# A change to a kernel

A Trainium2 kernel in raw Bass. Each change is traced through the code before it is run; then its result is given, and at the end why.

## The inputs

From the reference program:

~~~python
kernel_name = 'mk_macaron_d4_jaxref_r8_e379b7'
~~~

The reference program's inputs, by name, type and shape:

~~~text
L0_attn_x: float32 [16, 256, 128]
L0_attn_w_qkv: float32 [384, 128]
L0_attn_w_out: float32 [128, 128]
L0_ffn_Wg: float32 [128, 8]
L0_ffn_bg: float32 [8]
L0_ffn_We: float32 [8, 128, 128]
L0_ffn_be: float32 [8, 128]
L1_attn_wq: float32 [128, 128]
L1_attn_bq: float32 [128]
L1_attn_wk: float32 [128, 128]
L1_attn_bk: float32 [128]
L1_attn_wv: float32 [128, 128]
L1_attn_bv: float32 [128]
L1_attn_wo: float32 [128, 128]
L1_attn_bo: float32 [128]
L1_ffn_router_w: float32 [128, 16]
L1_ffn_router_b: float32 [16]
L1_ffn_w_gate: float32 [16, 128, 176]
L1_ffn_w_up: float32 [16, 128, 176]
L1_ffn_w_down: float32 [16, 176, 128]
L1_ffn_sw_gate: float32 [128, 176]
L1_ffn_sw_up: float32 [128, 176]
L1_ffn_sw_down: float32 [176, 128]
L2_attn_Wq: float32 [8, 128, 128]
L2_attn_bq: float32 [8, 128]
L2_attn_Wk: float32 [8, 128, 128]
L2_attn_bk: float32 [8, 128]
L2_attn_Wv: float32 [8, 128, 128]
L2_attn_bv: float32 [8, 128]
L2_attn_Wo: float32 [8, 128, 128]
L2_attn_bo: float32 [8, 128]
L2_attn_g1: float32 [8, 128]
L2_attn_be1: float32 [8, 128]
L2_attn_g2: float32 [8, 128]
L2_attn_be2: float32 [8, 128]
L2_attn_W1: float32 [8, 128, 512]
L2_attn_c1: float32 [8, 512]
L2_attn_W2: float32 [8, 512, 128]
L2_attn_c2: float32 [8, 128]
L2_attn_gf: float32 [128]
L2_attn_bef: float32 [128]
L2_ffn_gate_w: float32 [8, 128]
L2_ffn_gate_b: float32 [8]
L2_ffn_w1: float32 [8, 128, 176]
L2_ffn_b1: float32 [8, 176]
L2_ffn_w3: float32 [8, 128, 176]
L2_ffn_b3: float32 [8, 176]
L2_ffn_w2: float32 [8, 176, 128]
L2_ffn_b2: float32 [8, 128]
L2_ffn_sw1: float32 [128, 176]
L2_ffn_sb1: float32 [176]
L2_ffn_sw3: float32 [128, 176]
L2_ffn_sb3: float32 [176]
L2_ffn_sw2: float32 [176, 128]
L2_ffn_sb2: float32 [128]
L3_attn_Wqkv: float32 [384, 128]
L3_attn_Wout: float32 [128, 128]
L3_ffn_weight: float32 [128, 128]
L3_ffn_bias: float32 [128]
~~~

## The kernel

This version passes the check below. Parts that the changes do not touch are left out, as marked.

~~~python
import concourse.bass as bass
from concourse import mybir
from concourse.alu_op_type import AluOpType as ALU
import numpy as np
F32 = mybir.dt.float32
BF16 = mybir.dt.bfloat16
U32 = mybir.dt.uint32
ACT = mybir.ActivationFunctionType
AX = mybir.AxisListType
P = 128
B, S, D = 16, 256, 128
N = B * S
TPC = 4
CH = TPC * P
NCHUNK = N // CH
G = 2
H, HD = 16, 8
LN_EPS = 1e-5
class Mark:
    def __init__(self, lane, n, before=False):
        self.lane, self.n, self.before = lane, n, before
class Lane:
    def __init__(self, prog, name, eng, unit=1, primed=True):
        self.prog, self.name, self.eng, self.unit, self.primed = prog, name, eng, unit, primed
        self.sem = prog.nc.alloc_semaphore(f"{name}_steps")
        self.n = 0
        self.base = 0
        self.waited = {}
    def done(self, ins):
        ins.then_inc(self.sem, self.unit)
        self.n += 1
        return Mark(self, self.n)
    def need(self, *marks, apart=False):
        for m in marks:
            if m is None:
                continue
            seen = self.waited.get(m.lane.name)
            key = (0 if m.before else 1, m.n)
            if seen is not None and seen >= key:
                continue
            self.waited[m.lane.name] = key
            self.eng.wait_ge(m.lane.sem, m.lane.value(m))
            if apart:
                self.eng.sem_inc(self.prog.apart, 1)
    def value(self, m):
        if self.prog.index is None:
            return self.base + self.unit * m.n
        per = self.prog.steps[self.prog.loop_name].get(self.name, 0)
        assert self.primed or not m.before
        return self.base + self.unit * (self.prog.index * per + (m.n if m.before or not self.primed else per + m.n))
class Program:
    def __init__(self, nc, known):
        self.nc = nc
        self.first_build = known is None
        self.steps, self.tags = ({}, {}) if known is None else known
        self.T = Lane(self, "tensor", nc.tensor)
        self.V = Lane(self, "vector", nc.vector)
        self.A = Lane(self, "scalar", nc.scalar)
        self.G = Lane(self, "gpsimd", nc.gpsimd)
        self.S = Lane(self, "sync", nc.sync)
        self.lanes = [self.T, self.V, self.A, self.G]
        self.apart = nc.alloc_semaphore("waits_apart")
        self.index = None
        self.loop_name = None
    def dma_lane(self, name, eng):
        lane = Lane(self, name, eng, 16, primed=eng is not self.nc.gpsimd)
        self.lanes.append(lane)
        return lane
    def start_section(self):
        self.nc.all_engine_barrier()
        for lane in self.lanes:
            if lane.primed:
                lane.eng.sem_clear(lane.sem)
            lane.n = 0
            lane.waited = {}
        self.S.waited = {}
        self.nc.all_engine_barrier()
    def loop(self, name, count, body):
# ... lines 79 to 82 left out
        if count == 1:
            body(0)
        else:
# ... lines 86 to 89 left out
            with self.nc.Fori(0, count) as i:
# ... lines 91 to 93 left out
        for lane in self.lanes:
            if self.first_build:
                self.steps[name][lane.name] = lane.n
            assert self.steps[name][lane.name] == lane.n
            if lane.unit > 1 and lane.n:
                total = lane.unit * lane.n * (count if count == 1 or not lane.primed else count + 1)
                lane.eng.wait_ge(lane.sem, lane.base + total)
                if not lane.primed:
                    lane.base += total
    def tag(self, name, mark):
        self.tags[(self.loop_name, name)] = (mark.lane.name, mark.n)
        return mark
    def before(self, name):
        lane, n = self.tags.get((self.loop_name, name), ("vector", 0))
# ... lines 108 to 119 stand in the diff
        turn += 1
        if next(program, live) is live:
            live.remove(entry)
        else:
            entry[:3] = clock + pace[min(phase, len(pace) - 1)], turn, phase + 1
class Chip:
    def __init__(self, nc, prog, x_dram, out_dram):
        self.nc, self.prog = nc, prog
        self.T, self.V, self.A, self.G, self.S = prog.T, prog.V, prog.A, prog.G, prog.S
        self.buffers = {}
        self.x = self.sb("x", [P, N // P * D])
        self.bank = [[nc.alloc_psum_tensor(f"bank{g}{k}", [P, CH], F32) for k in range(4)] for g in range(G)]
        self.s_load = nc.alloc_semaphore("loads")
        self.s_store = nc.alloc_semaphore("stores")
        self.loads = 0
        self.last = {}
    def sb(self, name, shape, dtype=F32):
        if name not in self.buffers:
            self.buffers[name] = (self.nc.alloc_sbuf_tensor(name, shape, dtype), list(shape), dtype)
        t, s, d = self.buffers[name]
        assert s == list(shape) and d == dtype, name
        return t
    def quarter(self, g, j):
        return self.sb(f"heads{g}", [P, 4 * CH])[:, j * CH:(j + 1) * CH]
    def load(self, name, dram, dtype=F32):
        t = self.sb(name, list(dram.shape), dtype)
        self.nc.sync.dma_start(t[:, :], dram).then_inc(self.s_load, 16)
        self.loads += 1
        return t
    def latest(self, name):
        return self.last.get(name) or self.prog.before(name)
    def keep(self, name, mark):
        self.last[name] = self.prog.tag(name, mark)
        return mark
    def chunk(self, n):
        return self.x[:, bass.ts(n, TPC * D)]
    def free(self, g):
# ... lines 157 to 166 stand in the diff
def tiles(ap, inner=P):
    return ap.rearrange("p (t d) -> p t d", d=inner)
def load_chunk(c, ci, g, last):
    xc = c.sb(f"xc{g}", [P, CH])
# ... lines 171 to 197 stand in the diff
    return xn, m
def transpose_chunk(c, g, src, ready, bank, name="xnT", scale=None, bias=None):
    T, A, nc = c.T, c.A, c.nc
    dst = c.sb(f"{name}{g}", [P, CH])
    T.need(ready)
    for t in range(TPC):
        m = T.done(nc.tensor.transpose(bank[:, tile(t)], src[:, tile(t)], c.ident[:, :]))
    A.need(m)
    m = A.done(nc.scalar.activation(dst[:, :], bank[:, :], ACT.Identity,
                                    scale=1.0 if scale is None else scale, bias=0.0 if bias is None else bias))
    return dst, m
def router(c, g, xnT, xnT_ready, bank, n_experts, w_router, logit_bias=None, choice_bias=None):
    T, V, A, nc, E = c.T, c.V, c.A, c.nc, n_experts
# ... lines 211 to 213 left out
    wide = lambda ap: ap[:, :].unsqueeze(2).broadcast_to([P, TPC, E])
# ... lines 215 to 219 left out
    for t in range(TPC):
        m = T.done(nc.tensor.matmul(bank[:, t * E:t * E + E], xnT[:, tile(t)], w_router, start=True, stop=True))
    yield
    V.need(m)
    if logit_bias is not None:
        m = V.done(nc.vector.tensor_tensor(by_tile(logits[:, :]), by_tile(bank[:, 0:W]),
                                           logit_bias.unsqueeze(1).broadcast_to([P, TPC, E]), ALU.add))
# ... lines 227 to 234 left out
    m = A.done(nc.scalar.activation(probs[:, :], logits[:, :], ACT.Exp))
    yield
    V.need(m)
    m = V.done(nc.vector.tensor_reduce(row_sum[:, :], by_tile(probs[:, :]), AX.X, ALU.add))
    V.need(m)
    m = V.done(nc.vector.reciprocal(row_sum[:, :], row_sum[:, :]))
    V.need(m)
    m = V.done(nc.vector.tensor_tensor(by_tile(probs[:, :]), by_tile(probs[:, :]), wide(row_sum), ALU.mult))
    ranked = probs
    if choice_bias is not None:
        V.need(m)
        ranked = choice
        m = V.done(nc.vector.tensor_tensor(by_tile(choice[:, :]), by_tile(probs[:, :]),
                                           choice_bias.unsqueeze(1).broadcast_to([P, TPC, E]), ALU.add))
    V.need(m, apart=True)
    for t in range(TPC):
        m = V.done(nc.vector.max(top[:, t * 8:t * 8 + 8], ranked[:, t * E:t * E + E]))
    V.need(m, apart=True)
# ... lines 253 to 258 left out
    for k, hot in enumerate((hot0, hot1)):
        nth = indexf[:, :].rearrange("p (t k) -> p t k", k=8)[:, :, k:k + 1].broadcast_to([P, TPC, E])
        m = V.done(nc.vector.tensor_tensor(by_tile(hot[:, :]), c.expert_ids[:, 0:E].unsqueeze(1).broadcast_to([P, TPC, E]),
                                           nth, ALU.is_equal))
    V.need(m)
    m = V.done(nc.vector.tensor_tensor(hot0[:, :], hot0[:, :], hot1[:, :], ALU.add))
    yield
    return probs, hot0, m
def normalised_weights(c, g, E, probs, chosen, m, eps):
    V, nc = c.V, c.nc
# ... lines 269 to 271 left out
    m = V.done(nc.vector.tensor_tensor(probs[:, :], probs[:, :], chosen[:, :], ALU.mult))
    V.need(m)
    m = V.done(nc.vector.tensor_reduce(row_sum[:, :], by_tile(probs[:, :]), AX.X, ALU.add))
    V.need(m)
    if eps:
        m = V.done(nc.vector.tensor_scalar(row_sum[:, :], row_sum[:, :], eps, None, ALU.add))
        V.need(m)
    m = V.done(nc.vector.reciprocal(row_sum[:, :], row_sum[:, :]))
    V.need(m)
    m = V.done(nc.vector.tensor_tensor(by_tile(probs[:, :]), by_tile(probs[:, :]),
                                       row_sum[:, :].unsqueeze(2).broadcast_to([P, TPC, E]), ALU.mult))
    return m
E0 = 8
def linear_experts(c, ci, g):
    T, V, A, nc = c.T, c.V, c.A, c.nc
    bank = c.bank[g]
    xc, m = load_chunk(c, ci, g, [c.free(g)])
    yield
    xn, m = yield from layer_norm(c, g, xc, m)
    xnT, xnT_ready = transpose_chunk(c, g, xn, m, bank[0])
    yield
    probs, chosen, m = yield from router(c, g, xnT, xnT_ready, bank[1], E0, c.w["L0_Wg"][:, :],
# ... lines 294 to 298 left out
    for t in range(TPC):
        m = T.done(nc.tensor.transpose(bank[1][0:E0, tile(t)], probs[:, t * E0:t * E0 + E0], c.ident[:, :]))
# ... lines 301 to 312 left out
    free = [None] * 4
    turn = {}
    for pair in range(TPC // 2):
        for half in range(2):
            made = {}
            for t in (2 * pair, 2 * pair + 1):
                k = (2 * half + t) % 4
                T.need(free[k])
                made[t] = T.done(nc.tensor.matmul(bank[k][:, :], xnT[:, tile(t)],
                                                  c.w["L0_WeT"][:, half * 512:half * 512 + 512],
                                                  start=True, stop=True))
            yield
            for e in range(4):
                for t in (2 * pair, 2 * pair + 1):
                    k = (2 * half + t) % 4
                    V.need(made[t], turn.get(t))
                    col = t * E0 + half * 4 + e
# ... lines 330 to 339 left out
SCALE = HD ** -0.5
BPC = CH // S
QT = S // P
KV = 2 * P + 1
def project_heads(c, g, xnT, ready, w, name, free=None):
    T, V, nc, bank = c.T, c.V, c.nc, c.bank[g]
    out = c.sb(f"{name}{g}", [P, CH])
    swapped = c.sb(f"swapped{g}", [P, CH])
# ... lines 348 to 355 left out
    free = V.done(nc.vector.tensor_tensor(by_batch(swapped[:, :]), by_batch(bank[1][:, :]), table(1), ALU.mult))
# ... lines 357 to 359 left out
def split_rows(c, g, src, ready):
    Gp, nc = c.G, c.nc
    out = c.sb(f"kv{g}", [P, TPC * KV])
    def split(t, free):
        part = out[:, t % 2 * CH:(t % 2 + 1) * CH]
# ... lines 365 to 369 left out
def softmax_attention(c, ci, g, weights, mask, whole_batch):
    T, V, A, nc = c.T, c.V, c.A, c.nc
    bank = c.bank[g]
    w_q, w_k, w_v, w_o = weights
    xc, m = load_chunk(c, ci, g, [c.free(g)])
    yield
    xn, m = yield from layer_norm(c, g, xc, m)
    xnT, xnT_ready = transpose_chunk(c, g, xn, m, bank[0])
    yield
    q, q_ready, free = yield from project_heads(c, g, xnT, [xnT_ready], w_q, "q")
    k, k_ready, free = yield from project_heads(c, g, xnT, [free], w_k, "k", q_ready)
    k_heads = c.sb(f"heads{g}", [P, 4 * CH])
    A.need(k_ready)
    for j in range(4):
        k_ready = A.done(nc.scalar.activation(k_heads[:, j * CH:(j + 1) * CH], k[:, :], ACT.Copy,
                                              scale=c.w["every_fourth"][:, j:j + 1]))
# ... lines 386 to 394 left out
    exps, expsT = c.sb(f"exps{g}", [P, 4 * S]), c.sb(f"expsT{g}", [P, 4 * S])
# ... lines 396 to 405 left out
    def score(u):
# ... lines 407 to 424 left out
        for a in range(n):
            cols = slice(a * nk * P, (a + 1) * nk * P)
            expd[u] = A.done(nc.scalar.activation(
                exps[:, s * CH + cols.start:s * CH + cols.stop], bank[s][:, cols], ACT.Exp,
                bias=row_max[:, 4 * s + a:4 * s + a + 1], scale=SCALE, accum_out=row_sum[:, 4 * s + a:4 * s + a + 1]))
# ... lines 430 to 440 left out
    def turn(u):
# ... lines 442 to 446 left out
        eng, copy = (A, nc.scalar.copy) if nk > 1 else (V, nc.vector.tensor_copy)
# ... lines 448 to 480 left out
def add_projection(c, ci, g, xc, attT, ready, w_o, bias=None):
    T, V, nc, bank = c.T, c.V, c.nc, c.bank[g]
# ... lines 483 to 501 left out
VW = HD + 1
def feature_map(c, g, bank, ready, bias, neg_bias, bias1, out, tmp):
    A, V, nc = c.A, c.V, c.nc
# ... lines 505 to 509 left out
    return V.done(nc.vector.scalar_tensor_tensor(out=out[:, :], in0=bank[:, :], scalar=bias1, in1=tmp[:, :],
                                                 op0=ALU.add, op1=ALU.max))
def linear_attention(c, ci, g):
    T, V, A, nc = c.T, c.V, c.A, c.nc
    bank = c.bank[g]
    w, cols = c.w["L1_wqkvo"], c.w["L1_cols"]
    xc, m = load_chunk(c, ci, g, [c.free(g)])
    yield
    xn, m = yield from layer_norm(c, g, xc, m)
    xnT, m = transpose_chunk(c, g, xn, m, bank[0])
    yield
    T.need(m)
    q, k, tmp, tmp2 = (c.sb(f"{n}{g}", [P, CH]) for n in ("q", "k", "swapped", "att"))
    v = c.sb(f"values{g}", [P, TPC * H * VW])
    mq = T.done(nc.tensor.matmul(bank[1][:, :], w[:, 0:P], xnT[:, :], start=True, stop=True))
    mk = T.done(nc.tensor.matmul(bank[2][:, :], w[:, P:2 * P], xnT[:, :], start=True, stop=True))
# ... lines 526 to 528 left out
    q_ready = feature_map(c, g, bank[1], mq, cols[:, 0:1], cols[:, 1:2], cols[:, 2:3], q, tmp)
    k_ready = feature_map(c, g, bank[2], mk, cols[:, 3:4], cols[:, 4:5], cols[:, 5:6], k, tmp2)
# ... lines 531 to 539 left out
    for j in range(4):
        qz_ready = A.done(nc.scalar.activation(q_heads[:, j * CH:(j + 1) * CH], q[:, :], ACT.Copy,
                                               scale=c.w["every_fourth"][:, j:j + 1]))
    q_heads = q_heads[:, :].rearrange("p (j n) -> p j n", j=4)
    k_tok, state = c.sb(f"k_tok{g}", [P, BPC * P]), c.sb(f"state{g}", [P, BPC * H * VW])
# ... lines 545 to 558 left out
    att = c.sb(f"att{g}", [P, CH])
    expsT = c.sb(f"expsT{g}", [P, 4 * S])
    den = c.sb(f"inverse{g}", [P, H])
# ... lines 562 to 580 left out
    def weigh_values(u):
# ... lines 582 to 594 left out
        if r == 3:
            sums = bank[2][:, 0:H * VW].rearrange("p (h e) -> p h e", e=VW)
# ... lines 597 to 615 left out
    V, nc, cols = c.V, c.nc, c.w["L1_cols"]
# ... lines 617 to 620 left out
def more_layouts(f, rows):
    half = HD // 2
# ... lines 623 to 638 left out
    col = lambda v: v.reshape(-1, 1)
# ... lines 640 to 653 left out
F = 176
E1, CAPACITY = 16, 640
E2 = 8
def spread_weights(c, g, E, weights, m, bank):
    T, V, A, nc = c.T, c.V, c.A, c.nc
    K = 3 * (E + 1)
# ... lines 660 to 667 left out
    src = weights
    for k in range(3):
        m = V.done(nc.vector.tensor_copy(p4[:, :, k, 0:E], by_tile(src[:, :])))
        V.need(m)
        if k < 2:
            m = V.done(nc.vector.tensor_tensor(by_tile(rest[:, :]), by_tile(src[:, :]), p4[:, :, k, 0:E], ALU.subtract))
            V.need(m)
            src = rest
    yield
    T.need(m, apart=True)
# ... lines 678 to 681 left out
    ready = A.done(nc.scalar.copy(partsT[:, :], bank_bf[0:K, 0:CH]))
    full = c.sb(f"parts_f32_{g}", [K, CH])
    return partsT, full, A.done(nc.scalar.copy(full[:, :], bank_bf[0:K, 0:CH]))
def experts(c, g, E, xnT, partsT, ready, full, hidden, bias):
    T, V, A, nc, bank = c.T, c.V, c.A, c.nc, c.bank[g]
    w = c.w[f"ffn{E}"]
    rows = -(-(E + 1) * F // P)
# ... lines 689 to 696 left out
    read = None
    used = [None, None]
    pending = None
    def down_project(r, m):
        T.need(m)
        for t in range(TPC):
            used[r % 2] = T.done(nc.tensor.matmul(bank[3][:, tile(t)], hids[r % 2][:, tile(t)], down[:, tile(r)],
                                                  start=(r == 0 and t == 0 and not bias), stop=(r == rows - 1),
                                                  skip_group_check=True))
    for r in range(rows):
# ... lines 707 to 716 left out
        read = V.done(nc.vector.tensor_tensor(hid[:, :], act[:, :], bank[2][:, :], ALU.mult))
# ... lines 718 to 722 left out
    A, V, nc = c.A, c.V, c.nc
# ... lines 724 to 732 left out
def product_experts(c, ci, g):
    V, nc = c.V, c.nc
    xc, m = load_chunk(c, ci, g, [c.free(g)])
    yield
    xn, m = yield from layer_norm(c, g, xc, m)
    xnT, ready = transpose_chunk(c, g, xn, m, c.bank[g][0])
# ... lines 739 to 752 left out
HALF = CAPACITY // 2
# ... lines 754 to 756 left out
EXPERTS_WIDTH = max(4 * GATED_WIDTH + G * 4 * CAPACITY, N + 2 * 2100)
def prepare_routing(c):
    nc, V, prog = c.nc, c.V, c.prog
    c.bins = nc.dram_tensor("bins", (SPARE + G * 2 * TPC * P, D), F32, kind="Internal").ap()
# ... lines 761 to 765 left out
    nc.sync.dma_start(c.bins[0:SPARE, :].rearrange("(t p) d -> p t d", p=P),
                      zero[:, :].unsqueeze(1).broadcast_to([P, SPARE // P, D])).then_inc(zeroed, 16)
# ... lines 768 to 773 left out
def count_earlier(c, g, chosen, m, counts, bank):
    T, V, nc, W = c.T, c.V, c.nc, TPC * E1
# ... lines 776 to 781 left out
    T.done(nc.tensor.matmul(bank[:, 0:W], c.w["earlier"][:, :], chosen_bf[:, :], start=True, stop=False,
                            skip_group_check=True))
# ... lines 784 to 795 left out
def choose_rows(c, g, probs, chosen, counts, m):
    V, nc, K = c.V, c.nc, 2 * TPC
# ... lines 798 to 816 left out
    V.done(nc.vector.scalar_tensor_tensor(out=weight, in0=weight, scalar=0.5, in1=within[:, :],
                                          op0=ALU.mult, op1=ALU.mult))
    expert = c.sb(f"indexf{g}", [P, TPC * 8])[:, :].rearrange("p (t k) -> p k t", k=8)[:, 0:2, :]
    for rows in (result_row, place[:, :]):
        rows = rows.rearrange("p (k t) -> p k t", k=2)
# ... lines 822 to 834 left out
    T, V, A, nc, bank = c.T, c.V, c.A, c.nc, c.bank[g]
    T.need(*ready)
    for part, (at, rows) in enumerate(((0, P), (P, F - P))):
# ... lines 838 to 846 left out
def down(c, w, hidden, out, t, first=True):
    T, nc = c.T, c.nc
    T.done(nc.tensor.matmul(out, hidden[0][:, tile(t)], w[:, 2 * F:2 * F + P], start=True, stop=False,
                            skip_group_check=True))
    return T.done(nc.tensor.matmul(out, hidden[1][0:F - P, tile(t)], w[0:F - P, 2 * F + P:2 * F + 2 * P],
                                   start=False, stop=True, skip_group_check=True))
def route_tokens(c, ci, g):
    T, V, Gp, nc, bank = c.T, c.V, c.G, c.nc, c.bank[g]
    xc, m = load_chunk(c, ci, g, [c.free(g)])
    yield
    xn, m = yield from layer_norm(c, g, xc, m)
    xnT, ready = transpose_chunk(c, g, xn, m, bank[0])
# ... lines 859 to 862 left out
    m2 = yield from count_earlier(c, g, chosen, m, counts, bank[2])
# ... lines 864 to 867 left out
    V.need(m, apart=True)
    V.done(nc.vector.tensor_copy(c.routes[:, bass.ts(ci, 4 * TPC)], route[:, :]))
    Gp.need(m, apart=True)
# ... lines 871 to 876 left out
    hidden = [c.quarter(g, k) for k in range(2)]
# ... lines 878 to 890 left out
def expert_buffers(c):
    place, at = c.sb("experts", [P, EXPERTS_WIDTH]), [0]
# ... lines 893 to 898 left out
def fetch_weights(c, n, expert):
    w = expert_buffers(c)[0][n]
    src = c.d["dram_experts"][bass.ds(expert, 1), :, :].rearrange("a p n -> (a p) n")
    return c.keep(f"weights{n}", c.weights_in[n].done(c.nc.sync.dma_start(w, src)))
def fetch_bin(c, g, expert):
    src = c.bins[bass.ds(expert * CAPACITY, CAPACITY), :].rearrange("(t p) d -> p t d", p=P)
    return c.keep(f"bin{g}", c.bin_in[g].done(c.nc.sync.dma_start(tiles(expert_buffers(c)[1][g]), src)))
def run_expert(c, expert, g, n):
    T, V, A, S, nc, bank = c.T, c.V, c.A, c.S, c.nc, c.bank[g]
    weights, bins, binsT, hidden = expert_buffers(c)
    w, rows, rowsT, hidden = weights[n], bins[g], binsT[g], hidden[g]
    T.need(c.latest(f"bin{g}"), c.latest(f"read2_{g}"), c.latest(f"read3_{g}"))
    for t in range(BT):
        to = bank[3][:, tile(t)] if t < 4 else bank[2][:, 0:P]
        m = T.done(nc.tensor.transpose(to, rows[:, tile(t)], c.ident[:, :]))
    S.need(m, apart=True)
# ... lines 915 to 919 left out
    ready = [m, c.latest(f"weights{n}")]
    for h in range(2):
        part = slice(h * HALF, (h + 1) * HALF)
        m = yield from gate_and_up(c, g, w, rowsT[:, part], HALF, [x[:, part] for x in hidden], ready, None)
        ready = [m]
# ... lines 925 to 929 left out
    S.need(m, apart=True)
# ... lines 931 to 934 left out
    m2 = A.done(nc.scalar.copy(rowsT[:, 0:CH], bank[3][:, :]))
    c.keep(f"read2_{g}", m1)
    c.keep(f"read3_{g}", m2)
    S.need(m1, m2, apart=True)
# ... lines 939 to 941 left out
def gather_results(c, ci, g):
    V, Gp, nc = c.V, c.G, c.nc
    K = 2 * TPC
    route, rows = c.sb(f"route{g}", [P, 2 * K]), c.sb(f"bin_row{g}", [P, K], U32)
    V.need(c.free(g), apart=True)
# ... lines 947 to 949 left out
    xc, _ = load_chunk(c, ci, g, [])
    result = [c.sb(f"{name}{g}", [P, CH]) for name in ("q", "k")]
    Gp.need(m, apart=True)
# ... lines 953 to 963 left out
    for t in range(TPC):
        m = V.done(nc.vector.scalar_tensor_tensor(out=result[0][:, tile(t)], in0=result[1][:, tile(t)],
                                                  scalar=route[:, TPC + t:TPC + t + 1],
                                                  in1=result[0][:, tile(t)], op0=ALU.mult, op1=ALU.add))
    V.need(m)
    m = V.done(nc.vector.tensor_tensor(c.chunk(ci), result[0][:, :], xc[:, :], ALU.add))
    c.finish(g, m)
    yield
def routed_experts_stage(c, name):
    prog = c.prog
    c.routes = c.sb("routes", [P, NCHUNK * 4 * TPC])
    prog.start_section()
    c.V.done(c.nc.vector.memset(c.sb("expert_counts", [P, E1])[:, :], 0.0))
    run_chunks(c, name, route_tokens, SCHEDULE["route"])
    def first_loads(_):
        for n in range(2 * G):
            fetch_weights(c, n, n)
        for g in range(G):
            fetch_bin(c, g, g)
    prog.loop(name + "_first_loads", 1, first_loads)
    def four_experts(i):
        c.last = {}
        side_by_side([run_expert(c, i * (2 * G) + n, n % G, n) for n in range(2 * G)], *SCHEDULE["expert"])
    prog.loop(name + "_experts", E1 // (2 * G), four_experts)
    run_chunks(c, name + "_gather", gather_results, SCHEDULE["gather"])
BLOCK = 32
FP6_MAX = 7.5
def quantise(c, name, src, m, n, free):
    V, nc = c.V, c.nc
    W, nb = n * P, n * P // BLOCK
    dst, magic = c.sb(f"{name}", [P, W]), c.sb(f"{name}_magic" if n == 1 else name.replace("att", "q"), [P, W])
    scale = c.sb(f"{name}_scale", [P, nb])
    blocks = lambda ap: ap.rearrange("p (b k) -> p b k", k=BLOCK)
    spread = scale[:, :].unsqueeze(2).broadcast_to([P, nb, BLOCK])
    V.need(m, free)
    m = V.done(nc.vector.tensor_reduce(scale[:, :], blocks(src[:, :]), AX.X, ALU.max, apply_absolute_value=True))
    V.need(m)
    m = V.done(nc.vector.tensor_scalar(scale[:, :], scale[:, :], 1.0 / FP6_MAX, 1e-30, ALU.mult, ALU.max))
    inverse = c.sb(f"{name}_inverse", [P, nb])
    V.need(m)
    m = V.done(nc.vector.reciprocal(inverse[:, :], scale[:, :]))
    V.need(m)
    m = V.done(nc.vector.tensor_tensor(blocks(dst[:, :]), blocks(src[:, :]),
                                       inverse[:, :].unsqueeze(2).broadcast_to([P, nb, BLOCK]), ALU.mult))
# ... lines 1008 to 1012 left out
    m = V.done(nc.vector.tensor_scalar(magic[:, :], magic[:, :], 1.0, 1.5 * 2.0 ** 20, ALU.max, ALU.mult))
    V.need(m)
    m = V.done(nc.vector.tensor_tensor(dst[:, :], dst[:, :], magic[:, :], ALU.add))
# ... lines 1016 to 1019 left out
    m = V.done(nc.vector.tensor_tensor(blocks(dst[:, :]), blocks(dst[:, :]), spread, ALU.mult))
    return dst, m
def setup_quantised_linear(c):
    T, A, nc = c.T, c.A, c.nc
    steps = quantise(c, "weight_q", c.w["L3_weight"], None, 1, None)
    while True:
# ... lines 1026 to 1032 left out
    m = T.done(nc.tensor.transpose(c.bank[0][0][:, 0:P], dst[:, :], c.ident[:, :]))
    A.need(m)
    A.done(nc.scalar.copy(c.weight_qT[:, :], c.bank[0][0][:, 0:P]))
def quantised_linear(c, ci, g):
    T, V, nc, bank = c.T, c.V, c.nc, c.bank[g]
    xc, m = load_chunk(c, ci, g, [c.free(g)])
    yield
    xn, m = yield from layer_norm(c, g, xc, m)
    xq, m = yield from quantise(c, f"att{g}", xn, m, TPC, None)
# ... lines 1042 to 1048 left out
    m = V.done(nc.vector.tensor_tensor(tiles(xn[:, :]), tiles(bank[1][:, :]),
                                       c.w["L3_bias"][:, :].unsqueeze(1).broadcast_to([P, TPC, D]), ALU.add))
    V.need(m)
    m = V.done(nc.vector.scalar_tensor_tensor(out=c.chunk(ci), in0=xn[:, :], scalar=0.5, in1=xc[:, :],
                                              op0=ALU.mult, op1=ALU.add))
    c.finish(g, m)
    yield
SETUPS.update(ffn3a=setup_quantised_linear, ffn3b=setup_quantised_linear)
def expert_layouts(f, rows):
    def chunks(gate, up, down, E):
        n = -(-(E + 1) * F // P)
        pad = n * P - (E + 1) * F
        g, u = (np.pad(np.concatenate(list(a), 1), ((0, 0), (0, pad))).reshape(D, n, P) for a in (gate, up))
        dn = np.pad(np.concatenate(list(down), 0), ((0, pad), (0, 0))).reshape(n, P, D).transpose(1, 0, 2)
        return np.concatenate([np.stack([g, u], 2).reshape(D, -1), dn.reshape(P, -1)], 1)
    def gated(gate, up, down):
        rest = np.pad(down[P:], ((0, 2 * P - F), (0, 0)))
        return np.concatenate([gate, up, down[:P], rest], 1)
# ... lines 1067 to 1070 left out
    def biases(a, shared):
        n = -(-(E2 + 1) * F // P)
        v = np.concatenate([a.reshape(-1), shared])
        return np.pad(v, (0, n * P - v.size)).reshape(n, P).T
    cat = lambda experts, shared: list(experts) + [shared]
    b2 = np.concatenate([f["L2_ffn_b2"], f["L2_ffn_sb2"][None]], 0)
    out = {
        "L1_router": f["L1_ffn_router_w"], "L1_router_b": rows(f["L1_ffn_router_b"]),
        "shared16": gated(f["L1_ffn_sw_gate"], f["L1_ffn_sw_up"], f["L1_ffn_sw_down"]),
        "dram_experts": np.concatenate([np.stack([gated(*(f["L1_ffn_w_" + n][e] for n in ("gate", "up", "down")))
                                                  for e in range(E1)]), np.zeros((4, P, GATED_WIDTH), np.float32)]),
        "spare_rows": (np.arange(2 * TPC)[None, :] * P + np.arange(P)[:, None]),
        "L2_gateT": f["L2_ffn_gate_w"].T, "L2_gate_b": rows(f["L2_ffn_gate_b"]),
        "ffn8": chunks(cat(f["L2_ffn_w1"], f["L2_ffn_sw1"]), cat(f["L2_ffn_w3"], f["L2_ffn_sw3"]),
                       cat(f["L2_ffn_w2"], f["L2_ffn_sw2"]), E2),
        "L2_b13": np.stack([biases(f["L2_ffn_b1"], f["L2_ffn_sb1"]), biases(f["L2_ffn_b3"], f["L2_ffn_sb3"])],
                           2).reshape(P, -1),
        "L2_b2": np.concatenate([b2, b2, b2], 0),
        "selectors8": selectors(E2),
        "earlier": np.arange(P)[:, None] < np.arange(P)[None, :],
        "L3_weight": f["L3_ffn_weight"], "L3_bias": rows(f["L3_ffn_bias"]),
    }
    return {k: np.ascontiguousarray(v, dtype=np.float32) for k, v in out.items()}
# ... lines 1094 to 1230 stand in the diff
    xn, m = yield from layer_norm(c, g, xc, m)
    c.T.need(m)
    for t in range(TPC):
        m = c.T.done(c.nc.tensor.transpose(c.bank[g][0][:, tile(t)], xn[:, tile(t)], c.ident[:, :]))
    c.A.need(m)
    m = c.A.done(c.nc.scalar.copy(c.hT[:, bass.ts(ci, CH)], c.bank[g][0][:, :]))
    c.finish(g, m)
    yield
def leave_encoder(c, ci, g):
    T, V, nc, bank = c.T, c.V, c.nc, c.bank[g]
    h = c.sb(f"xnT{g}", [P, CH])
    V.need(c.free(g))
    m = V.done(nc.vector.tensor_copy(h[:, :], c.hT[:, bass.ts(ci, CH)]))
    xc, mx = load_chunk(c, ci, g, [])
    yield
    T.need(m)
    for t in range(TPC):
        m = T.done(nc.tensor.transpose(bank[0][:, tile(t)], h[:, tile(t)], c.ident[:, :]))
    yield
    xn, m = yield from layer_norm(c, g, bank[0], m)
    gf, bef = (c.w["L2_final"][:, k * D:(k + 1) * D].unsqueeze(1).broadcast_to([P, TPC, D]) for k in range(2))
    V.need(m)
    m = V.done(nc.vector.tensor_tensor(tiles(xn[:, :]), tiles(xn[:, :]), gf, ALU.mult))
    V.need(m)
    m = V.done(nc.vector.tensor_tensor(tiles(xn[:, :]), tiles(xn[:, :]), bef, ALU.add))
    V.need(m, mx)
    m = V.done(nc.vector.tensor_tensor(c.chunk(ci), xn[:, :], xc[:, :], ALU.add))
    c.finish(g, m)
    yield
def encoder_stage(c, name):
    nc = c.nc
    place = c.sb("experts", [P, EXPERTS_WIDTH])
    c.hT = place[:, 0:N]
    wt = [place[:, N + k * LAYER_WIDTH:N + (k + 1) * LAYER_WIDTH] for k in range(2)]
    arrived = [nc.alloc_semaphore(f"layer_weights{k}_arrived") for k in range(2)]
    def fetch(k, layer):
        nc.sync.dma_start(wt[k][:, :], c.d["dram_layers"][bass.ds(layer, 1), :, :].rearrange("a p n -> (a p) n"))\
            .then_inc(arrived[k], 16)
    fetch(0, 0)
    run_chunks(c, "enter", enter_encoder, SCHEDULE["enter"])
    with nc.Fori(0, L2 // 2) as pair:
        for k in range(2):
            nc.sync.wait_ge(arrived[k], 16)
# ... lines 1274 to 1280 stand in the diff
def encoder_layouts(f, rows):
    layers = []
    for n in range(L2):
        a = {k[len("L2_attn_"):]: v[n] for k, v in f.items() if k.startswith("L2_attn_") and v.shape[0] == L2}
# ... lines 1285 to 1291 stand in the diff
    layers.append(np.zeros_like(layers[0]))
    feature = np.arange(P)
    return {
        "dram_layers": np.ascontiguousarray(np.stack(layers), dtype=np.float32),
        "own_head": np.ascontiguousarray(feature[:, None] // HD == feature[None, :] // HD, dtype=np.float32),
        "own_head16": np.ascontiguousarray(feature[:, None] // HD == np.arange(H)[None, :], dtype=np.float32),
        "L2_final": np.concatenate([rows(f["L2_attn_gf"]), rows(f["L2_attn_bef"])], 1),
    }
def constants(c, d):
    G, nc = c.G, c.nc
    c.ident = c.sb("ident", [P, P])
    c.neg_half = c.sb("neg_half", [P, TPC * 4])
    c.expert_ids = c.sb("expert_ids", [P, 16])
    m = G.done(nc.gpsimd.memset(c.ident[:, :], 0.0))
    G.need(m)
# ... lines 1307 to 1312 stand in the diff
    G.need(Mark(G, G.n))
    G.done(nc.gpsimd.tensor_copy(c.ident_bf[:, :], c.ident[:, :]))
    V = c.V
    c.ones_bf = c.sb("ones_bf", [P, P], BF16)
    V.done(nc.vector.memset(c.ones_bf[:, :], 1.0))
SCHEDULE = {
    "ffn0": (0, [1.0]),
    "att0": (2, [1.0]),
    "route": (2, [1.0]),
    "expert": (4, [1.0]),
    "gather": (0, [1.0]),
# ... lines 1324 to 1330 stand in the diff
}
def build(nc, d, out, known, layouts, stages):
    prog = Program(nc, known)
    c = Chip(nc, prog, d["x"], out)
    c.d = d
    nc.sync.dma_start(tiles(c.x[:, :]), d["x"].rearrange("(t p) d -> p t d", p=P)).then_inc(c.s_load, 16)
    c.loads += 1
    c.w = {name: c.load(name, d[name], BF16 if is_bf16 else F32) for name, is_bf16 in layouts}
    for lane in (prog.T, prog.V, prog.A, prog.G):
        lane.eng.wait_ge(c.s_load, 16 * c.loads)
    constants(c, d)
    prepare_routing(c)
    prog.start_section()
# ... lines 1344 to 1357 left out
    for name, stage in every[stages[0]:stages[1]]:
        if name in WHOLE:
            WHOLE[name](c, name)
        else:
            if name in SETUPS:
                prog.start_section()
                SETUPS[name](c)
            run_chunks(c, name, stage, SCHEDULE[name[:4]])
    prog.start_section()
    nc.sync.dma_start(out.rearrange("(t p) d -> p t d", p=P), tiles(c.x[:, :])).then_inc(c.s_store, 16)
    nc.sync.wait_ge(c.s_store, 16)
    return prog.steps, prog.tags
STAGES = (0, 12)
BF16_CONSTANTS = ("masks", "earlier", "selectors8")
def laid_out(a):
    f = {k: np.ascontiguousarray(v) for k, v in a.items()}
    rows = lambda v: np.ascontiguousarray(np.broadcast_to(v.reshape(1, -1), (P, v.size)))
    w = {
        "L0_Wg": f["L0_ffn_Wg"],
        "L0_bg": rows(f["L0_ffn_bg"]),
# ... lines 1378 to 1380 left out
    w.update(more_layouts(f, rows))
    w.update(expert_layouts(f, rows))
    w.update(encoder_layouts(f, rows))
# ... lines 1384 to 1386 left out
def kernel(**inputs):
    import concourse.bacc as bacc
    from concourse.bass_utils import run_bass_kernel_spmd
    arrays = laid_out(inputs)
    x = np.ascontiguousarray(inputs["L0_attn_x"])
    layouts = [(k, v.dtype != np.float32) for k, v in arrays.items() if not k.startswith("dram_")]
    arrays["x"] = x.reshape(N, D)
    known = None
    for _ in range(2):
        nc = bacc.Bacc("TRN2", target_bir_lowering=False, num_devices=1)
        d = {k: nc.dram_tensor(f"in_{k}", v.shape, mybir.dt.from_np(v.dtype), kind="ExternalInput").ap()
             for k, v in arrays.items()}
        out = nc.dram_tensor("out", (N, D), F32, kind="ExternalOutput").ap()
        known = build(nc, d, out, known, layouts, STAGES)
    r = run_bass_kernel_spmd(nc, [{f"in_{k}": v for k, v in arrays.items()}], core_ids=[0])
    return r.results[0]["out"].reshape(x.shape)
~~~

## The check

Each version is built for the chip and then run in the instruction-level simulator with its race detector on. The run must end, and the outputs must be finite and agree with the reference within bounds. A version can fail by a data race, a semaphore race, a deadlock, NaN or inf, wrong values, a read of memory that it has not written, or a refusal by the build. The simulator fills memory that was never written with NaN and refuses most reads of bytes that still belong to an earlier tile.

## Change 1, to the kernel above

~~~diff
--- before.py
+++ after.py
@@ -108,12 +108,12 @@
         if n == 0 or self.index is None:
             return None
         return Mark({x.name: x for x in self.lanes}[lane], n, before=True)
-def side_by_side(programs, offset, pace):
+def side_by_side(programs, offset, pace, groups=G):
     waiting, live, clock, turn = list(programs), [], 0.0, 0
     while waiting or live:
-        while waiting and len(live) < G:
-            begin = clock + (offset if len(live) and len(waiting) == len(programs) - 1 else 0.0)
-            live.append([begin, turn, 0, waiting.pop(0)])
+        while waiting and len(live) < groups:
+            started = len(programs) - len(waiting)
+            live.append([clock if started >= groups else started * offset, turn, 0, waiting.pop(0)])
             turn += 1
         entry = min(live, key=lambda entry: entry[:2])
         clock, _, phase, program = entry
@@ -157,10 +157,10 @@
         return self.last.get(g) or self.prog.before(f"end{g}")
     def finish(self, g, mark):
         self.last[g] = self.prog.tag(f"end{g}", mark)
-def run_chunks(c, name, program, schedule, unroll=4, count=NCHUNK):
+def run_chunks(c, name, program, schedule, unroll=4, count=NCHUNK, groups=G):
     def body(i):
         c.last = {}
-        side_by_side([program(c, i * unroll + n, n % G) for n in range(unroll)], *schedule)
+        side_by_side([program(c, i * unroll + n, n % groups) for n in range(unroll)], *schedule, groups)
     c.prog.loop(name, count // unroll, body)
 def tile(t):
     return slice(t * P, (t + 1) * P)
@@ -171,27 +171,28 @@
     c.V.need(*last)
     copied = c.V.done(c.nc.vector.tensor_copy(xc[:, :], c.chunk(ci)))
     return xc, copied
-def layer_norm(c, g, src, ready, name="ln", out="xn"):
+def layer_norm(c, g, src, ready, xn=None, nt=TPC):
     V, Gp, nc = c.V, c.G, c.nc
     stats = c.sb(f"stats{g}", [P, TPC * 6])
     mean_var = c.sb(f"mean_var{g}", [P, TPC * 2])
     rstd = c.sb(f"rstd{g}", [P, TPC])
-    xn = c.sb(f"{out}{g}", [P, CH])
+    if xn is None:
+        xn = c.sb(f"xn{g}", [P, CH])
     V.need(ready)
-    for t in range(TPC):
+    for t in range(nt):
         m = V.done(nc.vector.bn_stats(stats[:, t * 6:t * 6 + 6], src[:, tile(t)]))
     V.need(m, apart=True)
-    for t in range(TPC):
+    for t in range(nt):
         m = V.done(nc.vector.bn_aggr(mean_var[:, t * 2:t * 2 + 2], stats[:, t * 6:t * 6 + 6]))
     yield
     Gp.need(m, apart=True)
-    var = tiles(mean_var[:, :], 2)[:, :, 1]
-    m = Gp.done(nc.gpsimd.tensor_scalar(rstd[:, :], var, LN_EPS, None, ALU.add))
+    var = tiles(mean_var[:, 0:2 * nt], 2)[:, :, 1]
+    m = Gp.done(nc.gpsimd.tensor_scalar(rstd[:, 0:nt], var, LN_EPS, None, ALU.add))
     Gp.need(m)
-    m = Gp.done(nc.gpsimd.tensor_tensor(rstd[:, :], rstd[:, :], c.neg_half[:, 0:TPC], ALU.pow))
-    yield
-    V.need(m)
-    for t in range(TPC):
+    m = Gp.done(nc.gpsimd.tensor_tensor(rstd[:, 0:nt], rstd[:, 0:nt], c.neg_half[:, 0:nt], ALU.pow))
+    yield
+    V.need(m)
+    for t in range(nt):
         m = V.done(nc.vector.tensor_scalar(xn[:, tile(t)], src[:, tile(t)], mean_var[:, t * 2:t * 2 + 1],
                                            rstd[:, t:t + 1], ALU.subtract, ALU.mult))
     yield
@@ -1094,137 +1095,134 @@
 L2, FF = 8, 512
 NF = FF // P
 LAYER = {"wq": P, "wkv": 2 * P, "wo": P, "w1": FF, "w2": FF, "bkv": 2 * P,
-         "bq": 1, "bo": 1, "g1": 1, "be1": 1, "c2": 1, "g2": 1, "be2": 1, "c1": NF}
+         "bq": 1, "bq1": 1, "bo": 1, "g1": 1, "be1": 1, "c2": 1, "g2": 1, "be2": 1, "c1": NF}
 LAYER_AT = {}
 for _name, _width in LAYER.items():
     LAYER_AT[_name] = (sum(LAYER[n] for n in LAYER_AT), _width)
 LAYER_WIDTH = sum(LAYER.values())
 ST = P + H
-def positive(c, g, tmp, t, ready, out, free=None):
-    A, V, nc = c.A, c.V, c.nc
-    V.need(ready, free)
-    shaped = tiles(tmp[:, :]) if len(t.shape) == 3 else tmp[:, :]
-    m = V.done(nc.vector.tensor_scalar(shaped, t, 0.0, None, ALU.min))
+def start_layer(c, wt):
+    V, nc = c.V, c.nc
+    w = {n: wt[:, a:a + width] for n, (a, width) in LAYER_AT.items()}
+    V.done(nc.vector.tensor_scalar(w["bq1"], w["bq1"], 1.0, None, ALU.add))
+    V.done(nc.vector.tensor_scalar(w["bkv"][:, 0:P], w["bkv"][:, 0:P], 1.0, None, ALU.add))
+def encoder_layer(c, batch, g, wt):
+    T, V, A, nc = c.T, c.V, c.A, c.nc
+    pair, half = g // 2, g % 2
+    low, high = slice(0, S), slice(S, 2 * S)
+    bank = c.bank[pair][2 * half:2 * half + 2]
+    w = {n: wt[:, a:a + width] for n, (a, width) in LAYER_AT.items()}
+    hT = c.hT[:, bass.ts(batch, S)]
+    def mine(name, width=CH):
+        return c.sb(f"{name}{pair}", [P, width])[:, half * width // 2:(half + 1) * width // 2]
+    def quarter(j):
+        return c.quarter(pair, j)[:, half * S:(half + 1) * S]
+    h, h_bo, q, k, kv = mine("xc"), quarter(0), mine("q"), mine("k"), mine("kv", TPC * KV)
+    V.need(c.free(g))
+    m = V.done(nc.vector.tensor_copy(h, hT))
+    m2 = V.done(nc.vector.tensor_scalar(h_bo, hT, w["bo"], None, ALU.add))
+    yield
+    T.need(m)
+    mq = T.done(nc.tensor.matmul(bank[0][:, low], w["wq"], h, start=True, stop=True))
+    yield
+    for t in range(QT):
+        mkv = T.done(nc.tensor.matmul(bank[1][:, t * 2 * P:(t + 1) * 2 * P], h[:, tile(t)], w["wkv"],
+                                      start=True, stop=True))
+    yield
+    q1, exp_q, exp_k = mine("swapped"), quarter(2), quarter(3)
+    A.need(mq, m2)
+    A.done(nc.scalar.activation(q1, bank[0][:, low], ACT.Identity, bias=w["bq1"]))
+    mq = A.done(nc.scalar.activation(exp_q, bank[0][:, low], ACT.Exp, bias=w["bq"]))
+    kv3 = kv.rearrange("p (t n) -> p t n", t=QT)
+    V.need(mkv)
+    V.done(nc.vector.memset(kv3[:, :, 2 * P:KV], 1.0))
+    kv_read = V.done(nc.vector.tensor_tensor(kv3[:, :, 0:2 * P], bank[1][:, :].rearrange("p (t n) -> p t n", t=QT),
+                                             w["bkv"].unsqueeze(1).broadcast_to([P, QT, 2 * P]), ALU.add))
+    yield
+    A.need(kv_read)
+    mk = A.done(nc.scalar.activation(tiles(exp_k), kv3[:, :, 0:P], ACT.Exp, bias=c.neg_one[:, :]))
+    yield
+    V.need(mq)
+    q_ready = V.done(nc.vector.scalar_tensor_tensor(out=q, in0=exp_q, scalar=1.0, in1=q1, op0=ALU.min, op1=ALU.max))
+    V.need(mk)
+    k_ready = V.done(nc.vector.scalar_tensor_tensor(out=tiles(k), in0=tiles(exp_k), scalar=1.0, in1=kv3[:, :, 0:P],
+                                                    op0=ALU.min, op1=ALU.max))
+    yield
+    T.need(q_ready, k_ready)
+    for t in range(QT):
+        m = T.done(nc.tensor.matmul(bank[0][:, S:S + P + 1], k[:, tile(t)], kv[:, t * KV + P:(t + 1) * KV],
+                                    start=(t == 0), stop=(t == QT - 1)))
+    yield
+    state = mine("encoder_state", 2 * ST)
+    V.need(m)
+    V.done(nc.vector.tensor_tensor(state[:, 0:P], bank[0][:, S:S + P], c.w["own_head"][:, :], ALU.mult))
+    m = V.done(nc.vector.tensor_scalar(state[:, P:ST], c.w["own_head16"][:, :], bank[0][:, S + P:S + P + 1], None,
+                                       ALU.mult))
+    yield
+    T.need(m)
+    for t in range(QT):
+        m = T.done(nc.tensor.matmul(bank[1][:, t * ST:(t + 1) * ST], q[:, tile(t)], state, start=True, stop=True))
+    yield
+    den, att_tok = mine("den", TPC * H), quarter(2)
+    sums = bank[1][:, 0:QT * ST].rearrange("p (t n) -> p t n", t=QT)
+    V.need(m)
+    m = V.done(nc.vector.tensor_scalar(den.rearrange("p (t h) -> p t h", t=QT), sums[:, :, P:ST], 1e-6, None, ALU.add))
+    V.need(m)
+    m = V.done(nc.vector.reciprocal(den, den))
+    V.need(m)
+    for t in range(QT):
+        m = V.done(nc.vector.tensor_tensor(
+            att_tok[:, tile(t)].rearrange("p (h d) -> p h d", d=HD), sums[:, t, 0:P].rearrange("p (h d) -> p h d", d=HD),
+            den[:, t * H:(t + 1) * H].unsqueeze(2).broadcast_to([P, H, HD]), ALU.mult))
+    yield
+    att = mine("att")
+    T.need(m)
+    for t in range(QT):
+        m = T.done(nc.tensor.transpose(bank[0][:, tile(t)], att_tok[:, tile(t)], c.ident[:, :]))
     A.need(m)
-    m = A.done(nc.scalar.activation(tmp[:, :], tmp[:, :], ACT.Exp))
-    yield
-    V.need(m)
-    return V.done(nc.vector.scalar_tensor_tensor(out=out[:, :], in0=t, scalar=1.0, in1=shaped,
-                                                 op0=ALU.add, op1=ALU.max))
-def encoder_layer(c, ci, g, wt):
-    T, V, A, nc, bank = c.T, c.V, c.A, c.nc, c.bank[g]
-    w = {n: wt[:, a:a + width] for n, (a, width) in LAYER_AT.items()}
-    hT = c.hT[:, bass.ts(ci, CH)]
-    f32 = lambda name, width=CH: c.sb(f"{name}{g}", [P, width])
-    h, h_bo, q, k, kv = f32("xc"), c.quarter(g, 0), f32("q"), f32("k"), f32("kv", TPC * KV)
-    V.need(c.free(g))
-    m = V.done(nc.vector.tensor_copy(h[:, :], hT))
-    m2 = V.done(nc.vector.tensor_scalar(h_bo[:, :], hT, w["bo"], None, ALU.add))
-    yield
-    T.need(m)
-    mq = T.done(nc.tensor.matmul(bank[0][:, :], w["wq"], h[:, :], start=True, stop=True))
-    yield
-    for t in range(TPC):
-        mkv = T.done(nc.tensor.matmul(bank[1 + t // 2][:, (t % 2) * 256:(t % 2) * 256 + 256], h[:, tile(t)], w["wkv"],
-                                      start=True, stop=True))
-    yield
-    A.need(mq, m2)
-    t_q = f32("swapped")
-    mq = A.done(nc.scalar.activation(t_q[:, :], bank[0][:, :], ACT.Identity, bias=w["bq"]))
-    kv3 = kv[:, :].rearrange("p (t n) -> p t n", t=TPC)
-    V.need(mkv)
-    m = V.done(nc.vector.memset(kv3[:, :, 2 * P:KV], 1.0))
-    for b in range(2):
-        kv_read = V.done(nc.vector.tensor_tensor(kv3[:, 2 * b:2 * b + 2, 0:2 * P],
-                                                 bank[1 + b][:, :].rearrange("p (t n) -> p t n", t=2),
-                                                 w["bkv"].unsqueeze(1).broadcast_to([P, 2, 2 * P]), ALU.add))
-    yield
-    q_ready = yield from positive(c, g, c.quarter(g, 2), t_q[:, :], mq, q)
-    k_ready = yield from positive(c, g, c.quarter(g, 3), kv3[:, :, 0:P], kv_read, KView(k))
-    T.need(k_ready)
-    for b in range(BPC):
-        for t in range(QT):
-            m = T.done(nc.tensor.matmul(bank[3][:, b * 256:b * 256 + P + 1], k[:, tile(b * QT + t)],
-                                        kv[:, (b * QT + t) * KV + P:(b * QT + t + 1) * KV],
-                                        start=(t == 0), stop=(t == QT - 1)))
-    yield
-    state = f32("encoder_state", BPC * ST)
-    V.need(m)
-    own, own16 = c.w["own_head"], c.w["own_head16"]
-    for b in range(BPC):
-        V.done(nc.vector.tensor_tensor(state[:, b * ST:b * ST + P], bank[3][:, b * 256:b * 256 + P], own[:, :], ALU.mult))
-        m = V.done(nc.vector.tensor_scalar(state[:, b * ST + P:(b + 1) * ST], own16[:, :],
-                                           bank[3][:, b * 256 + P:b * 256 + P + 1], None, ALU.mult))
-    yield
-    T.need(m, q_ready, kv_read)
-    for t in range(TPC):
-        b = t // QT
-        m = T.done(nc.tensor.matmul(bank[1 + t // 2][:, t % 2 * ST:(t % 2 + 1) * ST], q[:, tile(t)],
-                                    state[:, b * ST:(b + 1) * ST], start=True, stop=True))
-    yield
-    den, att_tok = c.sb(f"den{g}", [P, TPC * H]), c.quarter(g, 2)
-    V.need(m)
-    for b in range(2):
-        sums = bank[1 + b][:, 0:2 * ST].rearrange("p (t n) -> p t n", t=2)
-        m = V.done(nc.vector.tensor_scalar(den[:, b * 2 * H:(b + 1) * 2 * H].rearrange("p (t h) -> p t h", t=2),
-                                           sums[:, :, P:ST], 1e-6, None, ALU.add))
-    V.need(m)
-    m = V.done(nc.vector.reciprocal(den[:, :], den[:, :]))
-    V.need(m)
-    for t in range(TPC):
-        num = bank[1 + t // 2][:, t % 2 * ST:t % 2 * ST + P]
-        m = V.done(nc.vector.tensor_tensor(
-            att_tok[:, tile(t)].rearrange("p (h d) -> p h d", d=HD), num.rearrange("p (h d) -> p h d", d=HD),
-            den[:, t * H:(t + 1) * H].unsqueeze(2).broadcast_to([P, H, HD]), ALU.mult))
-    yield
-    att, m = transpose_chunk(c, g, att_tok, m, bank[0], "att")
-    yield
-    T.need(m)
-    for t in range(TPC):
-        T.done(nc.tensor.matmul(bank[3][:, tile(t)], att[:, tile(t)], w["wo"], start=True, stop=False))
-        m = T.done(nc.tensor.matmul(bank[3][:, tile(t)], h_bo[:, tile(t)], c.ident[:, :], start=False, stop=True))
-    yield
-    xn, m = yield from layer_norm(c, g, bank[3], m)
-    h1, m = transpose_chunk(c, g, xn, m, bank[0], "xnT", scale=w["g1"], bias=w["be1"])
-    yield
-    h1_c2 = c.quarter(g, 1)
-    V.need(m)
-    m2 = V.done(nc.vector.tensor_scalar(h1_c2[:, :], h1[:, :], w["c2"], None, ALU.add))
-    T.need(m)
-    hidden = [f32(name, 4 * S)[:, half * CH:(half + 1) * CH] for name in ("exps", "expsT") for half in range(2)]
+    m = A.done(nc.scalar.copy(att, bank[0][:, low]))
+    yield
+    T.need(m)
+    for t in range(QT):
+        T.done(nc.tensor.matmul(bank[1][:, tile(t)], att[:, tile(t)], w["wo"], start=True, stop=False))
+        m = T.done(nc.tensor.matmul(bank[1][:, tile(t)], h_bo[:, tile(t)], c.ident[:, :], start=False, stop=True))
+    yield
+    xn, m = yield from layer_norm(c, g, bank[1], m, mine("xn"), QT)
+    h1, h1_c2 = mine("xnT"), quarter(1)
+    T.need(m)
+    for t in range(QT):
+        m = T.done(nc.tensor.transpose(bank[0][:, tile(t)], xn[:, tile(t)], c.ident[:, :]))
+    A.need(m)
+    m = A.done(nc.scalar.activation(h1, bank[0][:, low], ACT.Identity, scale=w["g1"], bias=w["be1"]))
+    yield
+    V.need(m)
+    m2 = V.done(nc.vector.tensor_scalar(h1_c2, h1, w["c2"], None, ALU.add))
+    T.need(m)
+    hidden = [mine(name, 4 * S)[:, part] for name in ("exps", "expsT") for part in (low, high)]
     made = []
-    read = {}
-    for n in range(NF):
-        b = (1, 2, 0, 1)[n]
-        if b in read:
-            T.need(read[b])
-        m = T.done(nc.tensor.matmul(bank[b][:, :], w["w1"][:, tile(n)], h1[:, :], start=True, stop=True))
+    for n, to in enumerate((bank[0][:, high], bank[1][:, high], bank[0][:, low], bank[1][:, low])):
+        m = T.done(nc.tensor.matmul(to, w["w1"][:, tile(n)], h1, start=True, stop=True))
         A.need(m)
-        read[b] = A.done(nc.scalar.activation(hidden[n], bank[b][:, :], ACT.Gelu, bias=w["c1"][:, n:n + 1]))
-        made.append(read[b])
-        yield
-    T.need(m2)
-    for t in range(TPC):
-        T.done(nc.tensor.matmul(bank[3][:, tile(t)], h1_c2[:, tile(t)], c.ident[:, :], start=True, stop=False,
-                                skip_group_check=True))
+        made.append(A.done(nc.scalar.activation(hidden[n], to, ACT.Gelu, bias=w["c1"][:, n:n + 1])))
+        if n % 2:
+            yield
+    T.need(m2, made[0])
+    for t in range(QT):
+        to = bank[0][:, S + t * P:S + (t + 1) * P]
+        T.done(nc.tensor.matmul(to, h1_c2[:, tile(t)], c.ident[:, :], start=True, stop=False, skip_group_check=True))
         for n in range(NF):
             T.need(made[n])
-            m = T.done(nc.tensor.matmul(bank[3][:, tile(t)], hidden[n][:, tile(t)], w["w2"][:, tile(n)],
+            m = T.done(nc.tensor.matmul(to, hidden[n][:, tile(t)], w["w2"][:, tile(n)],
                                         start=False, stop=(n == NF - 1), skip_group_check=True))
         yield
-    xn, m = yield from layer_norm(c, g, bank[3], m)
-    T.need(m)
-    for t in range(TPC):
-        m = T.done(nc.tensor.transpose(bank[0][:, tile(t)], xn[:, tile(t)], c.ident[:, :]))
+    xn, m = yield from layer_norm(c, g, bank[0][:, high], m, mine("xn"), QT)
+    T.need(m)
+    for t in range(QT):
+        m = T.done(nc.tensor.transpose(bank[1][:, tile(t)], xn[:, tile(t)], c.ident[:, :]))
     A.need(m)
-    m = A.done(nc.scalar.activation(hT, bank[0][:, :], ACT.Identity, scale=w["g2"], bias=w["be2"]))
+    m = A.done(nc.scalar.activation(hT, bank[1][:, low], ACT.Identity, scale=w["g2"], bias=w["be2"]))
     c.finish(g, m)
     yield
-class KView:
-    def __init__(self, k):
-        self.k = k
-    def __getitem__(self, at):
-        return tiles(self.k[:, :])
 def enter_encoder(c, ci, g):
     xc, m = load_chunk(c, ci, g, [c.free(g)])
     yield
@@ -1274,7 +1272,10 @@
             c.prog.start_section()
             nc.sync.sem_clear(arrived[k])
             fetch(1 - k, pair * 2 + (k + 1))
-            run_chunks(c, f"layer{k}", lambda c, ci, g, k=k: encoder_layer(c, ci, g, wt[k]), SCHEDULE["layer"], NCHUNK)
+            start_layer(c, wt[k])
+            c.prog.start_section()
+            run_chunks(c, f"layer{k}", lambda c, batch, g, k=k: encoder_layer(c, batch, g, wt[k]), SCHEDULE["layer"],
+                       B, B, 2 * G)
     nc.sync.wait_ge(arrived[0], 16)
     run_chunks(c, "leave", leave_encoder, SCHEDULE["leave"])
 WHOLE = {"att2": encoder_stage, "ffn1a": routed_experts_stage, "ffn1b": routed_experts_stage}
@@ -1285,7 +1286,7 @@
         col = lambda v: v.reshape(-1, P).T
         part = {"wq": a["Wq"], "wkv": np.concatenate([a["Wk"], a["Wv"]], 1), "wo": a["Wo"], "w1": a["W1"],
                 "w2": a["W2"].reshape(NF, P, D).transpose(1, 0, 2).reshape(P, -1),
-                "bkv": rows(np.concatenate([a["bk"], a["bv"]])), "bq": col(a["bq"]), "bo": col(a["bo"]),
+                "bkv": rows(np.concatenate([a["bk"], a["bv"]])), "bq": col(a["bq"]), "bq1": col(a["bq"]), "bo": col(a["bo"]),
                 "g1": col(a["g1"]), "be1": col(a["be1"]), "c2": col(a["c2"]), "g2": col(a["g2"]),
                 "be2": col(a["be2"]), "c1": col(a["c1"])}
         layers.append(np.concatenate([part[k] for k in LAYER], 1))
@@ -1307,6 +1308,8 @@
     G.done(nc.gpsimd.affine_select(out=c.ident[:, :], in_=c.ident[:, :], compare_op=ALU.not_equal, fill=1.0, base=0,
                                    pattern=[[-1, P]], channel_multiplier=1))
     G.done(nc.gpsimd.memset(c.neg_half[:, :], -0.5))
+    c.neg_one = c.sb("neg_one", [P, 1])
+    G.done(nc.gpsimd.memset(c.neg_one[:, :], -1.0))
     G.done(nc.gpsimd.iota(c.expert_ids[:, :], [[1, 16]], base=0, channel_multiplier=0,
                           allow_small_or_imprecise_dtypes=True))
     c.ident_bf = c.sb("ident_bf", [P, P], BF16)
@@ -1324,7 +1327,7 @@
     "att1": (0, [1.0]),
     "ffn2": (2, [1.0]),
     "enter": (0, [1.0]),
-    "layer": (0, [1.0]),
+    "layer": (2, [1]),
     "leave": (0, [1.0]),
     "ffn3": (0, [1.0]),
     "att3": (2, [1.0]),
~~~

### Trace

**Step 1. Hunks in order.**
- `side_by_side`: `groups` parameter; the start clock becomes `started * offset` for the first `groups` programs.
- `run_chunks`: passes `groups`, and g is `n % groups`.
- `layer_norm`: `xn` may be supplied, and `nt` tiles are handled. `stats`, `mean_var` and `rstd` gain g = 2, 3.
- `LAYER`: new column `bq1`, so every later offset moves by one.
- `positive` and `KView` are removed. `start_layer` is new. `encoder_layer` now works on one batch of 256 tokens, with half of each SBUF buffer and two PSUM banks per g.
- `encoder_stage`: `start_layer`, one more `start_section`, and 16 programs in four groups.
- Layouts: `bq1` packed. Constants: `neg_one`. Schedule: `"layer": (2, [1])`.

**Step 2. Does the scheduler keep two programs of one g apart?** Starts are 0, 2, 4, 6. All programs have equal length, so they end in start order. Program 4 enters when program 0 leaves and takes g = 0; program 15 takes g = 3. `V.need(c.free(g))` waits for the previous `c.finish(g, m)`. For two groups, the old second start was `0 + offset` and the new one is `1 * offset`, which is the same. The count is 16 // 16 = 1, so `body(0)` runs with static indices.

**Step 3. Widths.** `LAYER_WIDTH` = 128+256+128+512+512+256+8+4 = 1804, below the 2100 reserved. The `part` dict holds `bq1`. Halves: kv 1028/2 = 514 = 2·257; state 288/2 = 144 = ST; den 64/2 = 32 = 2·16; exps 1024/2 = 512, split into two parts of 256. In PSUM, kv takes 512 columns, the state ends at column 256+129 = 385, and the sums take 288. All fit a bank of 512. SBUF growth is a few hundred bytes.

**Step 4. Arithmetic.** `q1` is x+1, and `op0=ALU.min, op1=ALU.max` gives max(min(exp x, 1), x+1). For x > 0 that is x+1, for x < 0 it is exp x, the same function as before. For k, `bkv[0:P]` carries the +1 and `bias=c.neg_one` removes it inside Exp. The value columns P:2P are untouched. Inputs of a size at which exp would overflow are not indicated.

**Step 5. Who writes the new constants?** `neg_one` comes from a gpsimd memset in `constants`, ahead of `prog.start_section()`. `bq1` and `bkv` are changed by V after `nc.sync.wait_ge(arrived[k], 16)` and a section start, and another `c.prog.start_section()` stands before their readers. The fetch that is under way fills `wt[1-k]`, not `wt[k]`. Clearing V's semaphore after a barrier follows the shape of `constants` then `prog.start_section()`; the barrier's inner workings are not printed.

**Step 6. Bank ownership between groups.** g = 0 has banks 0,1 of pair 0, g = 1 has 2,3, and g = 2, 3 likewise in pair 1. That is eight separate banks, so no two groups meet in one.

**Step 7. Inside one group, up to the first norm.**
- `mq` writes bank[0] low. A reads it twice; `q_ready` follows the second read, and T waits on `q_ready, k_ready` before writing bank[0] high.
- V's read of bank[1] (`kv_read`) precedes `k_ready` on V, and T waits for that before the sums go to bank[1].
- The att transposes into bank[0] wait for V's last read of the sums, which follows V's read of the state columns.
- A's copy out of bank[0] low is awaited before the `wo` matmuls, and those write bank[1] after V has finished the sums.
- The transposes of `xn` wait for V's last read of bank[1], and `T.need(m)` on h1 closes A's read of bank[0] low.

Every access so far is ordered for the whole bank, not only for its bytes.

**Step 8. The Gelu loop.** `for n, to in enumerate((bank[0][:, high], bank[1][:, high], bank[0][:, low], bank[1][:, low]))`.
- n=0: T writes bank[0] high. `A.need(m)`, then A reads bank[0] high, giving made[0].
- n=1: T writes bank[1] high and A reads it, giving made[1]. Yield.
- n=2: T writes bank[0] low. The removed `if b in read: T.need(read[b])` was the wait that stood here, and no `T.need(made[0])` replaces it.
- n=3: T writes bank[1] low, with nothing waiting for made[1].

The bytes differ, but the bank and all four quadrants are the same. PSUM (Partial Sum Buffer) in the Trainium skill states that a TensorE write and a ScalarE access to one bank and quadrant at once collide even at disjoint columns, and that the guard must go by bank.

**Step 9. Does another group's wait cover it?** Count the phases: h1 is phase 15, n=0,1 is phase 16, and n=2,3 is phase 17. The later starters come first at each clock, because their initial turns are lower. Take group 0 at phase 16, clock 16. At clock 17 group 3 runs phase 11, group 2 phase 13, group 1 phase 15, then group 0 phase 17. Group 3's T wait names A's att copy from clock 16, issued before made[0]. Group 1's wait names V's phase-14 result, also issued at clock 16 before group 0. Group 2 issues only gpsimd work. None of these marks lies after made[0]. At the very end, batch 15 reaches phase 17 with the others at phases 19, 21 and 23. At phase 23, batch 12 waits only on V's normalised result. Batch 14's phase 19 waits on its own older made values, already issued before. So made[0] of batch 15 stays uncovered too.

**Step 10. The down projection.** `T.need(m2, made[0])` precedes a write to bank[0] high. made[2] is A's read of bank[0] low and is waited for only inside `T.need(made[n])` at n=2, after the `h1_c2` matmul and the n=0,1 matmuls have written the same bank. This is the same kind of gap. By bytes it is clean: made[0] frees the high half.

**Step 11. The tail.** V reads bank[0] high after the last matmul. The transposes go to bank[1] low after made[3] and V's result. A writes `hT` after V's copies, long since ordered. Each accumulation closes before the next `start=True` in its bank, so cleared bits hurt nothing.

**Step 12. Weighing.** Shapes, values, space and semaphore counts hold. The uncovered place is T's n=2 write into bank[0] against A's n=0 read, then n=3 in bank[1], then the `h1_c2` matmul against made[2]. No wait orders these on any schedule, though their bytes are disjoint. A checker that goes by bank should report the first of them. One that goes only by bytes would let the version through, which keeps a pass quite possible. The forecast is a PSUM bank conflict.

Verdict before the run: it fails with a data race (chance of passing: 42 in 100).

### Result

The version failed with a data race.

~~~text
PsumBankConflict: PSUM bank conflict (core 0): PE WRITE(bank00) and the earlier Activation READ(bank00) both use PSUM bank 0, partitions 0-31, and nothing orders them: the earlier instruction is Activation instruction #1394 and engine PE is only synchronized with Activation instructions through #1393.
Prior Instruction I-17082 : ACT Activation wait:S[tensor_steps]>=51 out=[dt.float32@exps0_set:[[1024, 128], [1, 256]]] in=[dt.float32@bank00_set+256:[[512, 128], [1, 256]], dt.float32@experts_set+5896:[[8296, 128], [1, 1]], 1, 0] func=ActivationFunctionType.Gelu  update:S[scalar_steps]++1
Current Instruction I-17101 :  PE Matmult out=[dt.float32@bank00_set:[[512, 128], [1, 256]]] in=[dt.float32@xnT0_set:[[512, 128], [1, 256]], dt.float32@experts_set+4864:[[8296, 128], [1, 128]]] start_tensor_calc=True stop_tensor_calc=True tile_size=(128, 128) tile_position=(0, 0)  update:S[tensor_steps]++1
~~~

## Trying a fix

Step 8 found this fault: Activation #1394 (I-17082) is the n=0 Gelu reading bank00+256, I-17101 is the n=2 matmul into bank00, and PE is synchronized only through #1393. A repair must also close n=3 against made[1] and step 10's gap against made[2].

~~~diff
--- before.py
+++ after.py
@@ -1202,4 +1202,6 @@
     made = []
     for n, to in enumerate((bank[0][:, high], bank[1][:, high], bank[0][:, low], bank[1][:, low])):
+        if n >= 2:
+            T.need(made[n - 2])
         m = T.done(nc.tensor.matmul(to, w["w1"][:, tile(n)], h1, start=True, stop=True))
         A.need(m)
@@ -1207,5 +1209,5 @@
         if n % 2:
             yield
-    T.need(m2, made[0])
+    T.need(m2, made[2])
     for t in range(QT):
         to = bank[0][:, S + t * P:S + (t + 1) * P]
~~~

Each second-half matmul now waits for the Gelu that read its bank, and made[2] also covers made[0] on the same lane. Every awaited Gelu depends only on an earlier matmul, so no cycle arises. Lane counts, shapes and space stay the same. What remains is a second fault behind the first, in the later phases, the tail or the handover between batches, or in the values; the recount shows those ordered, so a pass is likely. Chance of passing: 85 in 100.

The patched version passed the check.

The pass bears out the cause: each same-bank pair of the Gelu loop and the down projection now has a wait, and the four groups, each with half buffers and two banks, stay as the change made them. The patch cures the fault, and each wait that it adds is one that the bank rule asks for. No run tested its two hunks apart, and the patched version was not run on a chip.

## Why change 1 failed

The rule comes from the PSUM page of the Trainium skill and from the message: a TensorE write and a ScalarE read of one bank and quadrant must be ordered, even at disjoint columns. The old loop used whole banks and guarded the only one it reused with `T.need(read[b])`; that wait was removed.

A chip would likely be harmed as well: the skill page reports `PSUM_COLLISION` and mostly wrong data for the reader when the two overlap.

The trace in hindsight. Step 8 decided it, naming the same n=2 write against the n=0 read.

Two details are false. Step 8, "was the wait that stood here": the old banks were (1, 2, 0, 1), so that wait fired at n=3 for bank 1, not at n=2. Step 9, "The later starters come first at each clock": true only of the first four programs; program 4 is appended with the newest turn, so in later rounds older programs run first. Its conclusion survives.

The result settles step 12's doubt: the checker goes by bank. The further gaps, n=3 against `made[1]` (step 8) and the `h1_c2` matmul against `made[2]` (step 10), were not reported; the patched version closes both. Step 5 left the barrier's workings unseen.

To carry over. When a change packs several matmul outputs into parts of one PSUM bank, check that each TensorE write to that bank is ordered, directly or through other waits, against every ScalarE or VectorE access of it in the same quadrant, whichever columns are touched.
